# A change to a kernel

A Trainium2 kernel in raw Bass. Each change is traced through the code before it is run; then its result is given, and at the end why.

## The inputs

The reference program's inputs, by name, type and shape:

~~~text
x: float32 [32, 128, 128]
ctx_1024: float32 [32, 120, 128]
fside_BxSxS2_0: float32 [32, 128, 120]
mask_BxSxS2_ik1: int32 [32, 128, 120]
mask_1x1xSxS2_bk1: bool [1, 1, 128, 120]
g_xattn: float32 [2]
g_ffn: float32 [2]
L0_xattn_wq_k: float32 [128, 128]
L0_xattn_wq_b: float32 [128]
L0_xattn_wk_k: float32 [128, 128]
L0_xattn_wk_b: float32 [128]
L0_xattn_wv_k: float32 [128, 128]
L0_xattn_wv_b: float32 [128]
L0_xattn_wo_k: float32 [128, 128]
L0_xattn_wo_b: float32 [128]
L0_ffn_Wg: float32 [128, 8]
L0_ffn_W1: float32 [8, 128, 512]
L0_ffn_b1: float32 [8, 512]
L0_ffn_W2: float32 [8, 512, 128]
L0_ffn_b2: float32 [8, 128]
L1_xattn_w_q: float32 [128, 128]
L1_xattn_b_q: float32 [128]
L1_xattn_w_k: float32 [128, 128]
L1_xattn_b_k: float32 [128]
L1_xattn_w_v: float32 [128, 128]
L1_xattn_b_v: float32 [128]
L1_xattn_w_o: float32 [128, 128]
L1_xattn_b_o: float32 [128]
L1_ffn_Wg: float32 [8, 128]
L1_ffn_W1: float32 [8, 512, 128]
L1_ffn_b1: float32 [8, 512]
L1_ffn_Wo: float32 [128, 256]
L1_ffn_bo: float32 [128]
~~~

## The kernel

This version passes the check below. Parts that the changes do not touch are left out, as marked.

~~~python
from contextlib import ExitStack
import concourse.bass as bass
from concourse import mybir
B, S, S2, D = 32, 128, 120, 128
H = 16
DH = D // H
E = 8
HID0 = 512
HID1 = 256
TOPK = 2
TOKENS = B * S
CAP = -(-TOKENS * TOPK * 105 // (E * 100))
SLOTS = E * CAP
CB = 4
NCH = B // CB
CT = CB * S
CK = CB * S2
RING = 3
RING_Y = 8
# ... lines 20 to 25 left out
SCALE = 1.0 / float(DH) ** 0.5
NEG_ADD = -998244352.0
NEG_SET = -float(2 ** 100)
SKIP = float(2 ** 20)
ALU = mybir.AluOpType
ACT = mybir.ActivationFunctionType
F32 = mybir.dt.float32
F32R = mybir.dt.float32r
BF16 = mybir.dt.bfloat16
I32 = mybir.dt.int32
U32 = mybir.dt.uint32
# ... lines 37 to 50 stand in the diff
R_UP, R_SG, R_GA, R_ACC = 3, 3, 4, 3
UNITS = B * PAIRS_E
class Waits:
    def __init__(self, eng):
        self.eng, self.stood = eng, {}
    def wait_ge(self, sem, value):
        if value > self.stood.get(sem.name, 0):
            self.stood[sem.name] = value
            self.eng.wait_ge(sem, value)
# ... lines 60 to 73 stand in the diff
OUT = dict(project=1, add=2)
def after_slot(j):
    return out_slot(j) + OUT["add"] + 1
SLOTS_MAIN = out_slot(NCH - 1) + 1
SLOTS_ALL = after_slot(NCH - 1) + POST["send"] + CB * TOPK + 1
def step_count(n, k):
    return n * ROUTE_STEPS + k if n < NCH else NCH * ROUTE_STEPS + (n - NCH) * WEIGH_STEPS + k
def flamingo(nc, t, out, scratch):
    top = ExitStack()
    def sem(name):
        return top.enter_context(nc.semaphore(name))
    def sems(name, n):
        return [sem(f"{name}{k}_") for k in range(n)]
    def sb(stack, name, shape, dt=F32):
        return stack.enter_context(nc.sbuf_tensor(name, shape, dt))
# ... lines 89 to 98 left out
    tg_f = sb(top, "tanh_g_ffn", [S, 2])
# ... lines 100 to 106 left out
    xn = sb(top, "xn_rows", [S, 3, CB, D])
    xnT = sb(top, "xn_T", [D, 2, CT])
    stats = sb(top, "ln_stats", [S, 2, CB, 6])
    mv = sb(top, "ln_mean_var", [S, 2, CB, 2])
    rs = sb(top, "ln_rstd", [S, 2, 6, CB])
    slot_w = sb(top, "slot_weight", [S, TOPK, B])
    slot_put = sb(top, "slot_put", [S, TOPK, B], I32)
    slot_get = sb(top, "slot_get", [S, TOPK, B], I32)
    ps = top.enter_context(nc.psum_tensor("psum", [128, 8, 512], F32))
# ... lines 116 to 127 left out
    ixf = sb(top, "r_index_f", [S, TOPK, CB])
    oh = sb(top, "r_onehot", [S, TOPK, CB, E])
    oh_b = sb(top, "r_onehot_sum", [S, CB, E], BF16)
    run_b = sb(top, "r_running", [S, E], BF16)
    run_f = sb(top, "r_running_f", [S, E])
    tot_f = sb(top, "r_chunk_total", [S, E])
    prod = sb(top, "r_prod", [S, TOPK, CB, E])
    pos = sb(top, "r_pos", [S, TOPK, CB])
    keep = sb(top, "r_keep", [S, TOPK, CB])
    dest = sb(top, "r_dest", [S, TOPK, CB])
    tmp = sb(top, "r_tmp", [S, TOPK, CB])
    gate_e = sb(top, "r_gate", [S, 3, CB])
    class Attention:
        def __init__(self, stack, l):
# ... lines 142 to 149 left out
            self.expS = buf("exp", [S, RING_E, 4, S2])
# ... lines 151 to 171 left out
    feed = ExitStack()
    got = sb(feed, "got_rows", [128, RING_Y, TOPK, D])
    xTs = sb(feed, "xn_T_out", [D, CT])
    xT1 = sb(feed, "xn_T1", [D, 2, CT])
    vw = sb(feed, "w1_T", [D, E, 2 * HID1])
    vlast = sb(feed, "w1_last", [D, 2, 2 * HID1])
    vo = sb(feed, "wo_T", [128, 2, D])
    not_last = sb(feed, "not_last", [D, 1])
    vbo = sb(feed, "bo_rows1", [S, D])
    comb = sb(feed, "comb", [S, NCH, CB, E])
    cw = sb(feed, "comb_work", [S, 4, CB, E])
    csum = sb(feed, "comb_sum", [S, 4, CB])
    with ExitStack() as mem:
        att1 = Attention(mem, 1)
    q_flat = qop[:].rearrange("p a b c -> p (a b c)")
    k_flat = kop[:].rearrange("p a b c d -> p (a b c d)")
    def laid(flat, dt, lo, n, width):
        return flat.bitcast(dt)[:, lo:lo + n * width].rearrange("p (s n) -> p s n", s=n)
    sg, ga, acc = (laid(q_flat, F32, lo * CT, n, CT) for lo, n in ((0, R_SG), (R_SG, R_GA), (R_SG + R_GA, R_ACC)))
    total, gT = (laid(k_flat, F32, lo * CT, 2, HID1) for lo in (2 * E + 4, 2 * E + 5))
    atts = (att0, att1)
    q_dram, k_dram = (scratch[n] for n in ("q", "k"))
    S_BANKS, T_BANKS, BANK_AV = (0, 1, 2), (3, 4), 5
# ... lines 195 to 197 left out
    ld_first, ld_w, ld_rows = sem("ld_first"), sem("ld_w"), sems("ld_rows", 2)
    const, kop_zero, spread0 = sem("const"), sem("kop_zero"), sem("spread0")
    spare_in = sem("spare_rows")
    cols_done, tanh_done, bo_done, run0 = sem("cols"), sem("tanh"), sem("bo"), sem("r_run0")
    ln_stats, ln_aggr, ln_pow, ln_rstd = sems("ln_stats", 2), sems("ln_aggr", 2), sems("ln_pow", 2), sems("ln_rstd", 2)
    ln_norm, ln_T, ln_Tout = sems("ln_norm", 2), sems("ln_T", 2), sems("ln_Tout", 2)
    mm_q, q_proj, q_part, q_left, q_out, q_in = sem("mm_q"), sem("q_proj"), sem("q_part"), sem("q_left"), sem("q_out"), sems("q_in", RING)
    mm_k, k_proj, k_part, k_left, k_out, k_in = sem("mm_k"), sem("k_proj"), sem("k_part"), sem("k_left"), sem("k_out"), sems("k_in", RING)
    x_bias, mm_v, v_done = sem("x_bias"), sem("mm_v"), sem("v_rows")
    mask_in, neg_done, group_in = sem("mask"), sem("neg"), sems("group", 2)
    score, row_max, exp_done, turned, taken_v, taken_a = sem("score"), sem("row_max"), sem("exp"), sem("exp_turned"), sem("exp_T_v"), sem("exp_T_a")
    inverse, inv_spread, inv_T, inv_rows, v_spread, av, o_T, mm_o, x_new = sem("inverse"), sem("spread_inv"), sem("inv_T"), sem("inv_rows"), sem("spread_v"), sem("av"), sem("o_T"), sem("out_project"), sem("x_new")
    mm_gate, mm_rank, rt, r_exp, zeroed, scatter = sem("gate_mm"), sem("rank_mm"), sem("r_step"), sem("r_exp"), sem("zero_slots"), sems("scatter", 2)
    ld_w2, ld_e, e_in, e_T, e_T_high, e_T_low = sem("ld_w2"), sems("ld_e", 2), sems("xe_in", 3), sem("e_T"), sem("e_T_high"), sem("e_T_low")
    e_w, e_up, e_gelu, e_down, e_y, y_out = sem("e_w"), sem("e_up"), sem("e_gelu"), sem("e_down"), sem("e_y"), sems("y_out", 3)
    gather, combine, ld_bo1, vbo_done = sems("gather", RING_Y), sem("combine"), sem("ld_bo1"), sem("f_bo")
    c_exp, f_xT, xT_out, xT_in, ld_last, f_less, ld_b1 = sem("c_exp"), sem("f_xT"), sem("xT_out"), sems("xT_in", 2), sems("ld_last", 2), sem("f_less"), sem("ld_b1")
    ld_f1, not_last_done, f_wh, f_wl, f_xh, f_xl = sem("ld_f1"), sem("not_last"), sem("f_wh"), sem("f_wl"), sem("f_xh"), sem("f_xl")
    f_up, f_sig, f_gated, f_sum, f_total = sem("f_up"), sem("f_sig"), sem("f_gated"), sem("f_sum"), sem("f_total")
    f_turn, f_gT, f_out, f_x, out_sem = sem("f_turn"), sem("f_gT"), sem("f_out"), sem("f_x"), sem("out")
    def wait_rows(on, c):
        if c == 0:
            on.wait_ge(ld_first, 96)
        else:
            on.wait_ge(ld_rows[min(c, 2) - 1], 32)
    def wait_x(on, l, c):
        if l == 0:
            wait_rows(on, c)
        else:
            on.wait_ge(combine, 2 * CB * (c + 1))
# ... lines 228 to 231 left out
    def group_rows(n):
        full_, part_ = divmod(JOBS[n][2], 128)
        return full_, part_
    def wait_taken(on, G):
        if G < 0:
            return
        l, (u, r) = G // (4 * B), divmod(G % (4 * B), 4)
# ... lines 239 to 249 left out
    def of_unit(w):
        i, p = divmod(w, PAIRS_E)
        c, b = divmod(i, CB)
        return i, c, b, p
    def row_behind(w, lag, at):
        i, p = divmod(w, PAIRS_E)
        return i - lag if p == at and 0 <= i - lag < B else None
    def tensor_program(pe):
        on = Waits(pe)
# ... lines 259 to 268 left out
        def turn_rows(who, n):
            bank = misc(("T", who, n), ln_Tout[who], n + 1)
            on.wait_ge(ld_first, 96)
            on.wait_ge(ln_norm[who], CB * (n + 1))
            for b in range(CB):
                ins = pe.transpose(bank[:, b * S:(b + 1) * S], xn[:, ln_slot(who, n), b, :], ident[:, :])
            ins.then_inc(ln_T[who], 1)
# ... lines 276 to 279 left out
        def project_k(C):
            l, c = divmod(C, NCH)
# ... lines 282 to 285 left out
        def project_v(C):
            l, c = divmod(C, NCH)
# ... lines 288 to 290 left out
            for b in range(CB):
                ins = pe.matmul(bank[0:S2, b * D:(b + 1) * D], ctxT[:, (c * CB + b) * S2:(c * CB + b + 1) * S2], wv[:, l, :], start=True, stop=True)
            ins.then_inc(mm_v, 1)
        def scores(l, i, r):
            U, (c, b) = l * B + i, divmod(i, CB)
# ... lines 296 to 302 left out
            pe.matmul(bank, ident_b, atts[l].neg[:, k, bb:bb + 1, :].broadcast_to([S, 4, S2]), start=True, stop=False)
            for u in range(2):
                pt = 2 * r + u
                ins = pe.matmul(bank[:, 2 * u:2 * u + 2, :], qop[:, C % RING, pt, b * S:(b + 1) * S],
                                kop[:, C % RING, pt, :, b * S2:(b + 1) * S2], start=False, stop=(u == 1))
            ins.then_inc(score, 1)
        def turn_exps(l, i, r):
            G = 4 * (l * B + i) + r
            on.wait_ge(exp_done, G + 1)
            wait_taken(on, G - 2)
            for u in range(4):
                ins = pe.transpose(ps[0:S2, T_BANKS[G % 2], u * S:(u + 1) * S], atts[l].expS[:, G % RING_E, u, :], ident[:, :])
            ins.then_inc(turned, 1)
        def weighted_sums(l, i):
# ... lines 317 to 322 left out
            for g in range(4):
                for j in range(4):
                    h, rows = 4 * j + g, slice(32 * j, 32 * j + 32)
                    ins = pe.matmul(sums[rows], vx[:, k2, h * 32:(h + 1) * 32], atts[l].expT[:, k2, h, :], start=(g == 0), stop=(g == 3), skip_group_check=True)
            ins.then_inc(av, 1)
# ... lines 328 to 332 left out
        def out_project(l, c):
# ... lines 334 to 336 left out
            for b in range(CB):
                ins = pe.matmul(bank[:, b * D:(b + 1) * D], atts[l].oT[:, (CB * c + b) % RING_O, :], wo[:, l, :], start=True, stop=True)
            ins.then_inc(mm_o, 1)
        def gate_logits(n):
            bank = misc(("gate", n), rt, step_count(n, 1))
            on.wait_ge(ln_Tout[1], n + 1)
            for b in range(CB):
                ins = pe.matmul(bank[:, b * E:(b + 1) * E], xnT[:, 1, b * S:(b + 1) * S], wg[:, n // NCH, :], start=True, stop=True)
            ins.then_inc(mm_gate, 1)
        def ranks(n):
            bank = misc(("rank", n), rt, step_count(n, 10))
            on.wait_ge(run0, 2)
            on.wait_ge(rt, step_count(n, 8))
            for b in range(CB):
                srcs = [(tri_b, oh_b[:, b, :])] + [(ones_b, oh_b[:, j, :]) for j in range(b)] + [(ones_b, run_b[:, :])]
                for s_, (lhs, rhs) in enumerate(srcs):
                    ins = pe.matmul(bank[:, b * E:(b + 1) * E], lhs, rhs, start=(s_ == 0), stop=(s_ == len(srcs) - 1))
            ins.then_inc(mm_rank, 1)
        def behind(l, s):
            for P in range(1, NCH + 2):
                o, at = s - start_slot(P), prep_at(P)
                if o == at["k_project"] and (l == 0 or 1 < P < NCH):
                    project_k(l * NCH + P)
                if o == at["turn"] and P < NCH:
                    turn_rows(0, l * NCH + P)
                if o == at["q_project"] and P < NCH:
                    project_q(l * NCH + P)
            for j in range(NCH):
# ... lines 365 to 367 left out
                if o == POST["turn"]:
                    turn_rows(1, n)
                if o == POST["gate"]:
                    gate_logits(n)
                if o == POST["ranks"] and l == 0:
                    ranks(n)
        def attention(l):
# ... lines 375 to 380 left out
            for s in range(SLOTS_MAIN):
                i, r = divmod(s, 4)
                if i < B:
                    scores(l, i, r)
                if 0 <= s - LAG_TURN < 4 * B:
                    turn_exps(l, *divmod(s - LAG_TURN, 4))
                if (s - LAG_ROWS) % 4 == 0 and 0 <= s - LAG_ROWS < 4 * B:
                    turn_inverse(l, (s - LAG_ROWS) // 4)
                if (s - LAG_SUM) % 4 == 0 and 0 <= s - LAG_SUM < 4 * B:
# ... lines 390 to 393 left out
        def e_turn(n):
# ... lines 395 to 397 left out
            for s_ in range(-(-w // 128)):
                r_ = min(128, w - 128 * s_)
                ins = pe.transpose(bank[:, s_ * 128:s_ * 128 + r_], xe[0:r_, n % 3, s_, :], ident[0:r_, 0:r_])
            ins.then_inc(e_T, 1)
        def e_ups(n):
# ... lines 403 to 406 left out
            for q in range(NC0):
                bank, wc = ps[:, H_BANKS[q], 0:w], slice(q * 128, (q + 1) * 128)
# ... lines 409 to 412 left out
        def e_downs(n):
# ... lines 414 to 417 left out
            for s_ in range(-(-w // 128)):
                r_ = min(128, w - 128 * s_)
                for q in range(NC0):
                    ins = pe.matmul(bank[0:r_, s_ * D:(s_ + 1) * D], hT[:, n % 2, q, s_ * 128:s_ * 128 + r_], w2[:, e_, q, :],
                                    start=(q == 0), stop=(q == NC0 - 1))
            ins.then_inc(e_down, 1)
# ... lines 424 to 436 left out
        def ups1(w):
            i, c, b, p = of_unit(w)
            rows = slice(b * S, (b + 1) * S)
# ... lines 440 to 454 left out
        def turn1(i):
            bank = misc(("turn", i), f_gT, i + 1)
            on.wait_ge(f_total, i + 1)
            for hc in range(2):
                ins = pe.transpose(bank[:, hc * S:(hc + 1) * S], total[:, i % 2, hc * 128:(hc + 1) * 128], ident[:, :])
            ins.then_inc(f_turn, 1)
        def down1(i):
# ... lines 462 to 464 left out
            for hc in range(2):
                ins = pe.matmul(bank[:, 0:D], gT[:, i % 2, hc * S:(hc + 1) * S], vo[:, hc, :], start=(hc == 0), stop=(hc == 1))
            ins.then_inc(f_out, 1)
# ... lines 468 to 485 left out
    def scalar_program(act):
        on = Waits(act)
        def take_turned(who, n):
# ... lines 489 to 493 left out
            if who and n >= NCH:
                on.wait_ge(not_last_done, 1)
                on.wait_ge(xT_out, 16 * (n - NCH))
                act.activation(xTs[:, :], ps[:, bank_of[("T", who, n)], :], ACT.Identity, bias=ident[:, D - 1:D], scale=not_last[:, 0:1]).then_inc(f_xT, 1)
            act.copy(xnT[:, who, :], ps[:, bank_of[("T", who, n)], :]).then_inc(ln_Tout[who], 1)
        def take_projected(k, C):
# ... lines 500 to 504 left out
            act.activation(f, ps[:, bank_of[("k" if k else "q", C)], 0:CK if k else CT], ACT.Identity, bias=cols[:, 2 * l + k:2 * l + k + 1],
# ... lines 506 to 511 left out
        def make_gates():
            on.wait_ge(ld_w, 128)
            act.activation(tg_x[:, :], g_in[:, 0:2], ACT.Tanh).then_inc(tanh_done, 1)
            act.activation(tg_f[:, :], g_in[:, 2:4], ACT.Tanh).then_inc(tanh_done, 1)
        def exps(l, i, r):
            U = l * B + i
            G = 4 * U + r
            on.wait_ge(row_max, G + 1)
            on.wait_ge(turned, G - RING_E + 1)
            on.wait_ge(inverse, U - 1)
            for u in range(4):
                h = 4 * r + u
                ins = act.activation(atts[l].expS[:, G % RING_E, u, :], ps[:, S_BANKS[G % 3], u * S2:(u + 1) * S2], ACT.Exp,
                                     bias=atts[l].shift[:, i % 2, h:h + 1], accum_out=atts[l].den[:, i % 2, h:h + 1])
            ins.then_inc(exp_done, 1)
        def take_exps(l, i, r):
            U = l * B + i
            on.wait_ge(turned, 4 * U + r + 1)
            on.wait_ge(av, U - 1)
            act.copy(atts[l].expT[:, i % 2, 4 * r:4 * r + 4, :], ps[0:S2, T_BANKS[(4 * U + r) % 2], :].rearrange("p (h q) -> p h q", h=4)).then_inc(taken_a, 1)
# ... lines 532 to 536 left out
        def early(l, s):
            if (s - LAG_ROWS) % 4 == 1 and 0 < s - LAG_ROWS < 4 * B:
                take_inverse(l, (s - LAG_ROWS) // 4)
            for P in range(1, NCH + 2):
                o, C, at = s - start_slot(P), l * NCH + P, prep_at(P)
                if (l == 0 or 1 < P < NCH) and o == at["k_take"]:
                    take_projected(1, C)
                if P < NCH and o == at["turned"]:
                    take_turned(0, C)
                if P < NCH and o == at["q_take"]:
                    take_projected(0, C)
            for j in range(NCH):
                if s - after_slot(j) == POST["turned"]:
                    take_turned(1, l * NCH + j)
        def behind(l, s):
            for P in range(1, NCH + 2):
                o, C, at = s - start_slot(P), l * NCH + P, prep_at(P)
                if (l == 0 or 1 < P < NCH) and o == at["k_part0"]:
                    part0(1, C)
                if P < NCH and o == at["q_part0"]:
                    part0(0, C)
            for j in range(NCH):
                o, n = s - after_slot(j), l * NCH + j
                if l == 0 and o == POST["exp"]:
                    on.wait_ge(rt, step_count(n, 7))
                    act.activation(gate_e[:, 1, :], gate_e[:, 0, :], ACT.Exp).then_inc(r_exp, 1)
                if l == 1 and o == POST["exp"]:
                    on.wait_ge(rt, step_count(n, 8))
                    act.activation(cw[:, 1], cw[:, 0], ACT.Exp).then_inc(c_exp, 1)
                    act.activation(csum[:, 1, :], csum[:, 0, :], ACT.Exp).then_inc(c_exp, 1)
        def attention(l):
# ... lines 568 to 570 left out
            take_turned(0, l * NCH)
            if l == 0:
                make_gates()
            take_projected(0, l * NCH)
            part0(0, l * NCH)
# ... lines 576 to 585 stand in the diff
            on.wait_ge(e_T, n + 1)
            on.wait_ge(e_up, NC0 * (n - 1))
            act.copy(xeh[:, n % 2, 0:w], ps[:, TURN_BANKS[n % 2], 0:w]).then_inc(e_T_high, 1)
        def e_gelus(n):
            e_, a, w = JOBS[n]
            on.wait_ge(ld_w2, 32)
            on.wait_ge(e_down, n - 1)
            for q in range(NC0):
                on.wait_ge(e_up, NC0 * n + q + 1)
                act.activation(hT[:, n % 2, q, 0:w], ps[:, H_BANKS[q], 0:w], ACT.Gelu_apprx_tanh, bias=b1[:, e_, q:q + 1]).then_inc(e_gelu, 1)
# ... lines 596 to 610 left out
        def expert1(w):
# ... lines 612 to 627 left out
            if i_turn is not None:
                on.wait_ge(f_turn, i_turn + 1)
                on.wait_ge(f_out, i_turn - 1)
                act.copy(gT[:, i_turn % 2, :], ps[:, bank_of[("turn", i_turn)], 0:2 * S]).then_inc(f_gT, 1)
# ... lines 632 to 643 left out
    def vector_program(dve):
        on = Waits(dve)
        def stat_rows(who, n, l, c):
            st, m_v = stats[:, who], mv[:, who]
            if who == 0:
                wait_x(on, l, c)
            else:
                on.wait_ge(x_new, l * NCH + c + 1)
            on.wait_ge(ln_aggr[who], CB * n)
# ... lines 653 to 672 stand in the diff
            on.wait_ge(v_spread, CB * (C - 1))
            dve.tensor_tensor(v_rows[:, C % 2], ps[0:S2, bank_of[("v", C)], :].rearrange("p (b d) -> p b d", b=CB),
                              bv[0:S2, l:l + 1, :].broadcast_to([S2, CB, D]), ALU.add).then_inc(v_done, 1)
        def maxima(l, i, r):
            U = l * B + i
            G = 4 * U + r
# ... lines 679 to 682 left out
        def take_exps(l, i, r):
            U, (c, b) = l * B + i, divmod(i, CB)
            dst, src = atts[l].expT[:, i % 2, 4 * r:4 * r + 4, :], ps[0:S2, T_BANKS[(4 * U + r) % 2], :].rearrange("p (h q) -> p h q", h=4)
            on.wait_ge(turned, 4 * U + r + 1)
            on.wait_ge(av, U - 1)
            if l == 0:
                on.wait_ge(group_in[c % 2], 16 * (c // 2 + 1))
                dve.tensor_tensor(dst, src, att0.gT[:, c % 2, b:b + 1, :].broadcast_to([S2, 4, S]), ALU.mult).then_inc(taken_v, 1)
            else:
                dve.tensor_copy(dst, src).then_inc(taken_v, 1)
# ... lines 693 to 697 left out
        def scale(l, i):
# ... lines 699 to 702 left out
            dve.tensor_tensor(atts[l].oT[:, i % RING_O, :], ps[:, BANK_AV, 0:S], atts[l].rden[:, i % 2, :], ALU.mult).then_inc(o_T, 1)
        def add_out(l, c):
            C = l * NCH + c
            xs = x[:, c * CB:(c + 1) * CB, :]
            on.wait_ge(mm_o, C + 1)
            on.wait_ge(x_bias, CB * (C + 1))
            dve.scalar_tensor_tensor(xs, ps[:, bank_of[("o", C)], :].rearrange("p (b d) -> p b d", b=CB), tg_x[:, l:l + 1], xs, ALU.mult, ALU.add).then_inc(x_new, 1)
        def take_logits(n):
            on.wait_ge(mm_gate, n + 1)
            on.wait_ge(rt, step_count(n, 0))
            dve.tensor_copy(lg[:], ps[:, bank_of[("gate", n)], 0:CB * E].rearrange("p (b e) -> p b e", b=CB)).then_inc(rt, 1)
        def top_two(n):
            on.wait_ge(rt, step_count(n, 1))
            for b in range(CB):
                ins = dve.max(mx8[:, b, :], lg[:, b, :])
            ins.then_inc(rt, 1)
            on.wait_ge(rt, step_count(n, 2))
            for b in range(CB):
                ins = dve.max_index(ix8[:, b, :], mx8[:, b, :], lg[:, b, :])
            ins.then_inc(rt, 1)
        def one_hot(n):
            on.wait_ge(rt, step_count(n, 3))
            dve.tensor_copy(ixf[:], ix8[:, :, 0:TOPK].rearrange("p b k -> p k b")).then_inc(rt, 1)
            on.wait_ge(rt, step_count(n, 4))
            on.wait_ge(ld_w, 128)
            for j in range(TOPK):
                dve.tensor_tensor(oh[:, j], iota8[:].rearrange("p (o e) -> p o e", o=1).broadcast_to([S, CB, E]),
                                  ixf[:, j, :].rearrange("p (b o) -> p b o", o=1).broadcast_to([S, CB, E]), ALU.is_equal).then_inc(rt, 1)
        def choose_sum(n):
            dve.tensor_tensor(gate_e[:, 0, :], mx8[:, :, 1], mx8[:, :, 0], ALU.subtract).then_inc(rt, 1)
            on.wait_ge(rt, step_count(n, 6))
            dve.tensor_tensor(oh_b[:], oh[:, 0], oh[:, 1], ALU.add).then_inc(rt, 1)
        def take_ranks(n):
            on.wait_ge(mm_rank, n + 1)
            for j in range(TOPK):
                dve.tensor_tensor(prod[:, j], oh[:, j], ps[:, bank_of[("rank", n)], 0:CB * E].rearrange("p (b e) -> p b e", b=CB), ALU.mult).then_inc(rt, 1)
        def positions(n):
            on.wait_ge(rt, step_count(n, 10))
            dve.tensor_reduce(pos[:], prod[:], AX_X, ALU.add).then_inc(rt, 1)
            dve.tensor_reduce(tot_f[:], oh_b[:].rearrange("p b e -> p e b"), AX_X, ALU.add).then_inc(rt, 1)
            on.wait_ge(r_exp, n + 1)
            dve.tensor_scalar(gate_e[:, 2, :], gate_e[:, 1, :], 1.0, None, ALU.add).then_inc(rt, 1)
            on.wait_ge(rt, step_count(n, 11))
            dve.tensor_scalar(keep[:], pos[:], float(CAP), None, ALU.is_lt).then_inc(rt, 1)
            dve.scalar_tensor_tensor(dest[:], ixf[:], float(CAP), pos[:], ALU.mult, ALU.add).then_inc(rt, 1)
            on.wait_ge(rt, step_count(n, 12))
# ... lines 749 to 770 stand in the diff
            on.wait_ge(rt, step_count(n, 0))
            dve.tensor_tensor(csum[:, 0, :], mx8[:, :, 1], mx8[:, :, 0], ALU.subtract).then_inc(rt, 1)
        def combination(c):
            n = NCH + c
            second = csum[:, 1, :].rearrange("p (b o) -> p b o", o=1).broadcast_to([S, CB, E])
            inverse = csum[:, 3, :].rearrange("p (b o) -> p b o", o=1).broadcast_to([S, CB, E])
            on.wait_ge(c_exp, 2 * c + 2)
            dve.tensor_reduce(csum[:, 2, :], cw[:, 1], AX_X, ALU.add).then_inc(rt, 1)
            on.wait_ge(rt, step_count(n, 9))
            dve.scalar_tensor_tensor(csum[:, 2, :], csum[:, 2, :], EPS_GATE, csum[:, 1, :], ALU.mult, ALU.add).then_inc(rt, 1)
            on.wait_ge(rt, step_count(n, 10))
            dve.tensor_scalar(csum[:, 2, :], csum[:, 2, :], 1.0, None, ALU.add).then_inc(rt, 1)
            on.wait_ge(rt, step_count(n, 11))
            dve.reciprocal(csum[:, 3, :], csum[:, 2, :]).then_inc(rt, 1)
            dve.tensor_tensor(cw[:, 2], oh[:, 1], second, ALU.mult).then_inc(rt, 1)
            on.wait_ge(rt, step_count(n, 13))
# ... lines 787 to 802 stand in the diff
            on.wait_ge(combine, 2 * i + 1)
            dve.scalar_tensor_tensor(x[:, i, :], got[:, i % RING_Y, 1, :], slot_w[:, 1, i:i + 1], x[:, i, :], ALU.mult, ALU.add).then_inc(combine, 1)
        def early(l, s):
            if 0 < s < 16 * NCH and s % 16 == 13 and s // 16 + 1 < NCH:
                take_v(l * NCH + s // 16 + 1)
            for c in range(NCH):
                if s - out_slot(c) == OUT["add"]:
                    add_out(l, c)
                if s - after_slot(c) == POST["logits"]:
                    take_logits(l * NCH + c)
                if l == 0 and s - after_slot(c) == POST["take_ranks"]:
                    take_ranks(c)
        def behind(l, s):
            for P in range(1, NCH):
                o, C, at = s - start_slot(P), l * NCH + P, prep_at(P)
                if l == 1 and P == 2 and -5 <= o < -1:
                    add_y(CB * P + o + 5)
                if l == 1 and P > 2 and o in (-8, -6, -4, -2):
# ... lines 821 to 834 stand in the diff
                    one_hot(n)
                    if l == 0:
                        choose_sum(n)
                    else:
                        top_exponents(j)
# ... lines 840 to 852 stand in the diff
                early(l, s)
                if i < B:
                    maxima(l, i, r)
                if (s - LAG_INV) % 4 == 0 and 0 <= s - LAG_INV < 4 * B:
                    invert(l, (s - LAG_INV) // 4)
                if 0 <= s - LAG_TURN < 4 * B and (l == 0 or (s - LAG_TURN) % 4 < 3):
                    take_exps(l, *divmod(s - LAG_TURN, 4))
                if (s - LAG_O) % 4 == 0 and 0 <= s - LAG_O < 4 * B:
                    scale(l, (s - LAG_O) // 4)
                behind(l, s)
        def split_low0(e_):
# ... lines 864 to 867 left out
            dve.tensor_tensor(w1l[:, e_ % 2], w1[:, e_], w1h[:, e_ % 2].bitcast(F32), ALU.subtract).then_inc(e_w, 1)
        def e_low(n):
            w = JOBS[n][2]
            on.wait_ge(e_T_high, n + 1)
            dve.tensor_tensor(xel[:, n % 2, 0:w], ps[:, TURN_BANKS[n % 2], 0:w], xeh[:, n % 2, 0:w].bitcast(F32), ALU.subtract).then_inc(e_T_low, 1)
        def e_take(n):
# ... lines 874 to 878 left out
            ins = dve.tensor_tensor(yb[:, n % 3, 0:full_, :], y3[:, 0:full_, :], b2[:, e_:e_ + 1, :].broadcast_to([128, full_, D]), ALU.add)
            if part_:
                ins = dve.tensor_tensor(yb[0:part_, n % 3, full_, :], y3[0:part_, full_, :], b2[0:part_, e_, :], ALU.add)
            ins.then_inc(e_y, 1)
# ... lines 883 to 894 left out
        def low_weights(e_):
            on.wait_ge(f_wh, e_ + 1)
            dve.tensor_tensor(vl[:, e_, :], vw[:, e_, :], vh[:, e_, :].bitcast(F32), ALU.subtract).then_inc(f_wl, 1)
        def low_rows(c):
            on.wait_ge(f_xh, c + 1)
            dve.tensor_tensor(xl[:, c % 2, :], xT1[:, c % 2, :], xh[:, c % 2, :].bitcast(F32), ALU.subtract).then_inc(f_xl, 1)
        def take_out(i):
            on.wait_ge(f_out, i + 1)
            on.wait_ge(rt, step_count(NCH + i // CB, WEIGH_STEPS))
            dve.scalar_tensor_tensor(x[:, i, :], ps[:, bank_of[("down", i)], 0:D], tg_f[:, 1:2], x[:, i, :], ALU.mult, ALU.add).then_inc(f_x, 1)
        def expert1(w):
# ... lines 906 to 915 left out
            if w < UNITS:
                on.wait_ge(f_sig, w + 1)
                on.wait_ge(rt, step_count(NCH + c, 15))
# ... lines 919 to 925 left out
                for k in range(2):
                    half = slice(k * HID1, (k + 1) * HID1)
                    dve.scalar_tensor_tensor(dst[:, half], ps[:, 2 * (w % R_UP) + k, 0:HID1], comb[:, c, b, 2 * p + k:2 * p + k + 1],
                                             sg[:, w % R_SG, half], ALU.mult, ALU.mult).then_inc(f_gated, 1)
            i_down = row_behind(w, 2, 1)
            if i_down is not None:
                take_out(i_down)
        on.wait_ge(ld_first, 96)
        for j in (0, 2):
            dve.tensor_scalar(cols[:, j:j + 1], cols[:, j:j + 1], SCALE, None, ALU.mult).then_inc(cols_done, 1)
# ... lines 936 to 942 stand in the diff
        on.wait_ge(ld_w, 128)
        take_v(0)
        attention(0)
        for s in range(SLOTS_MAIN, SLOTS_ALL):
            early(0, s)
            behind(0, s)
        experts0()
        on.wait_ge(ld_bo1, 16)
        dve.tensor_scalar(vbo[:], vbo[:], tg_f[:, 1:2], None, ALU.mult).then_inc(vbo_done, 1)
        dve.tensor_scalar(not_last[:], ident[:, D - 1:D], -1.0, 1.0, ALU.mult, ALU.add).then_inc(not_last_done, 1)
# ... lines 953 to 959 stand in the diff
        for s in range(SLOTS_MAIN, SLOTS_ALL):
            early(1, s)
            behind(1, s)
            expert1(s - SLOTS_MAIN)
        for w in range(SLOTS_ALL - SLOTS_MAIN, UNITS + 2 * PAIRS_E):
            expert1(w)
    def gpsimd_program(pool):
        on = Waits(pool)
        def clear_ring(r):
            pool.memset(kop[:, r].rearrange("p a b c -> p (a b c)").bitcast(U32), 0).then_inc(kop_zero, 1)
        def powers(who, n):
            r_s, m_v = rs[:, who], mv[:, who]
            on.wait_ge(const, 1)
            on.wait_ge(ln_aggr[who], CB * (n + 1))
            on.wait_ge(ln_norm[who], CB * n)
# ... lines 975 to 983 stand in the diff
                on.wait_ge(scatter[n % 2], 128 * (n // 2))
            else:
# ... lines 986 to 992 stand in the diff
            on.wait_ge(v_done, l * NCH + c + 1)
            on.wait_ge(spread0, 1)
            on.wait_ge(av, U - 1)
            pool.tensor_copy(bass.AP(dst.tensor, dst.offset, [list(dst.ap[0]), [128, 4], [40, 4], [1, DH]]), v.rearrange("p (j g d) -> p j g d", j=4, g=4)).then_inc(v_spread, 1)
        def spread_inverse(l, i):
# ... lines 998 to 1000 left out
            pool.tensor_copy(atts[l].invs[:, i % 2], atts[l].inv[:, i % 2, :].rearrange("p (h o) -> p h o", o=1).broadcast_to([S, H, DH])).then_inc(inv_spread, 1)
        def left0(k, C):
            f, p, dram_out, part, left = split_of(k, C)
            on.wait_ge(part, 2 * C + 1)
            pool.tensor_tensor(f, f, p[:, 0, :], ALU.subtract).then_inc(left, 1)
# ... lines 1006 to 1009 left out
        def left1(k, C):
            f, p, dram_out, part, left = split_of(k, C)
            on.wait_ge(part, 2 * C + 2)
            pool.tensor_tensor(p[:, 2, :], f, p[:, 1, :], ALU.subtract).then_inc(left, 1)
        def add_bias(C):
            l, c = divmod(C, NCH)
            on.wait_ge(ln_norm[0], CB * (C + 1))
            on.wait_ge(bo_done, 2)
            for b in range(CB):
                pool.tensor_tensor(x[:, c * CB + b, :], x[:, c * CB + b, :], bo[:, l, :], ALU.add).then_inc(x_bias, 1)
        def masks(c):
            on.wait_ge(mask_in, 16 * (c + 1))
            on.wait_ge(score, 16 * (c - 1))
            pool.tensor_scalar(att0.neg[:, c % 2], att0.m_in[:], -NEG_ADD, NEG_ADD, ALU.mult, ALU.add).then_inc(neg_done, 1)
# ... lines 1024 to 1035 stand in the diff
            on.wait_ge(combine, 2 * (i - RING_Y) + 2)
            pool.indirect_dma_start(got[:, i % RING_Y, j, :], None, scratch["y"][:, :], bass.IndirectOffsetOnAxis(slot_get[:, j, i:i + 1], 0),
                                    bounds_check=SLOTS - 1, oob_is_err=True).then_inc(gather[i % RING_Y], 16)
        def behind(l, s):
            for P in range(1, NCH + 2):
                o, C, at = s - start_slot(P), l * NCH + P, prep_at(P)
                if l == 1 and 2 < P < NCH and -16 <= o < -8:
                    bring(CB * P + (o + 16) // 2, o % 2)
                if l == 0 or 1 < P < NCH:
                    if o == at["k_left0"]:
                        left0(1, C)
                    if o == at["k_part1"]:
                        part1(1, C)
                    if o == at["k_left1"]:
                        left1(1, C)
                if P < NCH:
                    if o == at["power"]:
                        powers(0, C)
                    if o == at["norm"]:
                        normalise_rows(0, C, P)
                    if o == at["q_left0"]:
                        left0(0, C)
                    if o == at["q_part1"]:
                        part1(0, C)
                    if o == at["q_left1"]:
                        left1(0, C)
                    if o == at["bias"]:
# ... lines 1063 to 1066 left out
                clear_ring(2)
            if l == 0 and s % 16 == 12 and s // 16 + 1 < NCH:
                masks(s // 16 + 1)
            for j in range(NCH):
                o = s - after_slot(j)
                if o == POST["power"]:
# ... lines 1073 to 1078 stand in the diff
            for s in range(SLOTS_MAIN):
                i, r = divmod(s, 4)
                if r == 1 and i < B:
                    spread_v(l, i)
                if (s - LAG_INV) % 4 == 0 and 0 <= s - LAG_INV < 4 * B:
                    spread_inverse(l, (s - LAG_INV) // 4)
                behind(l, s)
        def less_last(e_):
            on.wait_ge(ld_f1, 32)
            on.wait_ge(ld_last[e_ % 2], 16 * (e_ // 2 + 1))
            pool.tensor_tensor(vw[:, e_, :], vw[:, e_, :], vlast[:, e_ % 2, :], ALU.subtract).then_inc(f_less, 1)
        def expert1(w):
# ... lines 1091 to 1093 left out
            if p > 0:
# ... lines 1095 to 1097 left out
                pool.tensor_tensor(acc[:, i % R_ACC, :], acc[:, i % R_ACC, :], ga[:, m % R_GA, :], ALU.add).then_inc(f_sum, 1)
            if p == PAIRS_E - 1:
                on.wait_ge(f_sum, (PAIRS_E - 1) * (i + 1))
                on.wait_ge(f_turn, i - 1)
                pool.tensor_tensor(total[:, i % 2, :], acc[:, i % R_ACC, 0:HID1], acc[:, i % R_ACC, HID1:2 * HID1], ALU.add).then_inc(f_total, 1)
# ... lines 1103 to 1141 left out
    def sync_program(sp):
        on = Waits(sp)
# ... lines 1144 to 1150 left out
        def part_out(k, C, slot, part, count, same):
# ... lines 1152 to 1154 left out
            src = p[:, part:part + 1, :].broadcast_to([D, count, width]) if same else p[:, part:part + count, :]
            if C >= NCH:
                on.wait_ge((k_in if k else q_in)[(C - NCH) % RING], 32 * ((C - NCH) // RING + 1))
            sp.dma_start((k_dram if k else q_dram)[c][:, slot:slot + count, :], src).then_inc(dram_out, 16)
        def parts_out(k, C, p):
# ... lines 1160 to 1164 left out
            slot, part, count, same = (((0, 0, 3, True), (3, 1, 2, True), (5, 2, 1, True)) if k else
                                       ((5, 0, 1, False), (3, 0, 2, False), (0, 0, 3, False)))[p]
            part_out(k, C, slot, part, count, same)
# ... lines 1168 to 1185 left out
        def load_masks(c):
            sl = slice(c * CB, (c + 1) * CB)
            on.wait_ge(neg_done, c)
            sp.dma_start(att0.m_in[:], t["mask0"][:, sl, :]).then_inc(mask_in, 16)
# ... lines 1190 to 1192 left out
        def zero_slots(k):
            flat = scratch["xe"].rearrange("n d -> (n d)")
            at = k * 128 * 1024
            w = min(1024, (SLOTS * D - at) // 128)
            sp.dma_start(flat[at:at + w * 128].rearrange("(p n) -> p n", p=128), t["zero_rows"][:, 0:w]).then_inc(zeroed, 16)
# ... lines 1198 to 1211 left out
        def behind(l, s):
            for c in range(NCH):
                if l == 1 and s - after_slot(c) == POST["turned"] + 1:
# ... lines 1215 to 1219 left out
            if l == 0 and s >= 16 and s - 16 < -(-SLOTS // 1024):
                zero_slots(s - 16)
            for P in range(1, NCH + 2):
                o, C, at = s - start_slot(P), l * NCH + P, prep_at(P)
                with_k, with_q = l == 0 or 1 < P < NCH, P < NCH
                if with_k and o in at["k_out"]:
                    parts_out(1, C, at["k_out"].index(o))
                if with_q and o in at["q_out"]:
                    parts_out(0, C, at["q_out"].index(o))
                if with_q and o == at["q_fetch"]:
                    fetch_q(C)
                if with_k and o == at["k_fetch"]:
# ... lines 1232 to 1244 left out
        def expert1(w):
            c, at = divmod(w, PAIRS_E * CB)
            if at == 8 and c + 2 < NCH:
                fetch_xT(c + 2)
            if at == 12 and c > 0:
# ... lines 1250 to 1312 left out
        sp.dma_start(vbo[:], t["f1_bo"].partition_broadcast(S)).then_inc(ld_bo1, 16)
# ... lines 1314 to 1334 left out
def kernel(**inputs):
# ... lines 1336 to 1377 left out
    scratch = {
        "q": nc.dram_tensor("scratch_q", (NCH, D, 6, CT), BF16, kind="Internal").ap(),
        "k": nc.dram_tensor("scratch_k", (NCH, D, 6, CK), BF16, kind="Internal").ap(),
        "xe": nc.dram_tensor("scratch_xe", (SLOTS, D), F32, kind="Internal").ap(),
# ... lines 1382 to 1387 left out
~~~

## The check

Each version is built for the chip and then run in the instruction-level simulator with its race detector on. The run must end, and the outputs must be finite and agree with the reference within bounds. A version can fail by a data race, a semaphore race, a deadlock, NaN or inf, wrong values, a read of memory that it has not written, or a refusal by the build. The simulator fills memory that was never written with NaN and refuses most reads of bytes that still belong to an earlier tile.

## Change 1, to the kernel above

~~~diff
--- before.py
+++ after.py
@@ -37,14 +37,14 @@
 U8 = mybir.dt.uint8
 AX_X = mybir.AxisListType.X
 RING_O = 8
-RING_E = 3
+RING_E = 4
 NC0 = HID0 // 128
 GW = 3 * 128
 GROUPS = [(a, min(GW, CAP - a)) for a in range(0, CAP, GW)]
 NG = len(GROUPS)
 JOBS = [(e, a, w) for e in range(E) for a, w in GROUPS]
 NJ = len(JOBS)
-LAG_TURN, LAG_INV, LAG_ROWS, LAG_SUM, LAG_O = 2, 5, 7, 8, 9
+LAG_TURN, LAG_INV, LAG_ROWS, LAG_SUM, LAG_O = 3, 6, 8, 9, 10
 ROUTE_STEPS = 25
 WEIGH_STEPS = 17
 PAIRS_E = E // 2
@@ -60,14 +60,14 @@
 def start_slot(P):
     return {1: 0, 2: 5}.get(P, 16 * (P - 2))
 NEAR = dict(k_project=0, k_take=1, k_part0=1, k_left0=1, k_part1=2, k_left1=2, k_out=(1, 2, 3), k_fetch=12,
-            stat=0, power=1, rstd=2, norm=3, turn=4, turned=5, bias=8,
+            stat=0, power=1, norm=3, turn=4, turned=5, bias=8,
             q_project=5, q_take=6, q_part0=6, q_left0=6, q_part1=7, q_left1=7, q_out=(6, 7, 8), q_fetch=12)
 FAR = dict(k_project=0, k_take=1, k_part0=2, k_left0=3, k_part1=3, k_left1=4, k_out=(5, 7, 9), k_fetch=16,
-           stat=0, power=2, rstd=4, norm=6, turn=10, turned=11, bias=10,
+           stat=0, power=2, norm=5, turn=10, turned=11, bias=10,
            q_project=14, q_take=15, q_part0=16, q_left0=17, q_part1=17, q_left1=18, q_out=(19, 21, 23), q_fetch=26)
 def prep_at(P):
     return NEAR if P == 1 else FAR
-POST = dict(stat=0, power=2, rstd=4, norm=6, turn=10, turned=11, gate=14, logits=15, top=16, one_hot=17, exp=18,
+POST = dict(stat=0, power=2, norm=5, turn=10, turned=11, gate=14, logits=15, top=16, one_hot=17, exp=18,
             ranks=21, take_ranks=22, positions=23, slots=24, send=26, weigh=22, add_bo=23)
 def out_slot(c):
     return 4 * (CB * c + CB - 1) + LAG_O
@@ -576,10 +576,10 @@
             for s in range(SLOTS_MAIN):
                 i, r = divmod(s, 4)
                 early(l, s)
+                if l == 1 and r == (LAG_TURN + 3) % 4 and 0 <= s - LAG_TURN < 4 * B:
+                    take_exps(l, *divmod(s - LAG_TURN, 4))
                 if i < B:
                     exps(l, i, r)
-                if l == 1 and r == (LAG_TURN + 3) % 4 and 0 <= s - LAG_TURN < 4 * B:
-                    take_exps(l, *divmod(s - LAG_TURN, 4))
                 behind(l, s)
         def e_high(n):
             w = JOBS[n][2]
@@ -653,20 +653,9 @@
             for b in range(CB):
                 dve.bn_stats(st[:, b, :], x[:, c * CB + b, :]).then_inc(ln_stats[who], 1)
             on.wait_ge(ln_stats[who], CB * (n + 1))
-            on.wait_ge(ln_rstd[who], 4 * n)
+            on.wait_ge(ln_norm[who], CB * n)
             for b in range(CB):
                 dve.bn_aggr(m_v[:, b, :], st[:, b, :]).then_inc(ln_aggr[who], 1)
-        def rstd(who, n):
-            r_s, m_v = rs[:, who], mv[:, who]
-            y, t_, r, m_r = (r_s[:, j, :] for j in range(4))
-            on.wait_ge(ln_pow[who], 2 * n + 2)
-            dve.tensor_tensor(t_, y, y, ALU.mult).then_inc(ln_rstd[who], 1)
-            on.wait_ge(ln_rstd[who], 4 * n + 1)
-            dve.scalar_tensor_tensor(t_, r_s[:, 4, :], -0.5, t_, ALU.mult, ALU.mult).then_inc(ln_rstd[who], 1)
-            on.wait_ge(ln_rstd[who], 4 * n + 2)
-            dve.scalar_tensor_tensor(r, t_, 1.5, y, ALU.add, ALU.mult).then_inc(ln_rstd[who], 1)
-            on.wait_ge(ln_rstd[who], 4 * n + 3)
-            dve.scalar_tensor_tensor(m_r, m_v[:, :, 0], -1.0, r, ALU.mult, ALU.mult).then_inc(ln_rstd[who], 1)
         def take_v(C):
             l = C // NCH
             on.wait_ge(mm_v, C + 1)
@@ -749,22 +738,6 @@
             dve.tensor_tensor(run_f[:], run_f[:], tot_f[:], ALU.add).then_inc(rt, 1)
             on.wait_ge(rt, step_count(n, 13))
             dve.reciprocal(gate_e[:, 0, :], gate_e[:, 2, :]).then_inc(rt, 1)
-        def slots(n):
-            sl = slice(n * CB, (n + 1) * CB)
-            on.wait_ge(rt, step_count(n, 15))
-            dve.tensor_scalar(slot_get[:, :, sl], dest[:], float(SLOTS - 1), None, ALU.min).then_inc(rt, 1)
-            dve.tensor_scalar(tmp[:], keep[:], -SKIP, SKIP, ALU.mult, ALU.add).then_inc(rt, 1)
-            on.wait_ge(rt, step_count(n, 16))
-            dve.tensor_copy(run_b[:], run_f[:]).then_inc(rt, 1)
-            on.wait_ge(rt, step_count(n, 17))
-            dve.tensor_tensor(gate_e[:, 1, :], gate_e[:, 1, :], gate_e[:, 0, :], ALU.mult).then_inc(rt, 1)
-            on.wait_ge(rt, step_count(n, 19))
-            dve.tensor_tensor(slot_put[:, :, sl], dest[:], tmp[:], ALU.add).then_inc(rt, 1)
-            on.wait_ge(rt, step_count(n, 22))
-            dve.tensor_scalar(tmp[:], keep[:], tg_f[:, 0:1], None, ALU.mult).then_inc(rt, 1)
-            on.wait_ge(rt, step_count(n, 23))
-            for j in range(TOPK):
-                dve.tensor_tensor(slot_w[:, j, sl], gate_e[:, j, :], tmp[:, j, :], ALU.mult).then_inc(rt, 1)
         def top_exponents(c):
             n = NCH + c
             dve.tensor_tensor(cw[:, 0], lg[:], mx8[:, :, 0:1].broadcast_to([S, CB, E]), ALU.subtract).then_inc(rt, 1)
@@ -787,16 +760,8 @@
             dve.tensor_tensor(cw[:, 3], cw[:, 2], oh[:, 0], ALU.add).then_inc(rt, 1)
             on.wait_ge(rt, step_count(n, 14))
             dve.tensor_tensor(comb[:, c], cw[:, 3], inverse, ALU.mult).then_inc(rt, 1)
-        def add_bo(c):
-            n = NCH + c
             on.wait_ge(rt, step_count(n, 15))
             dve.tensor_reduce(csum[:, 0, :], comb[:, c], AX_X, ALU.add).then_inc(rt, 1)
-            on.wait_ge(rt, step_count(n, 16))
-            on.wait_ge(ln_norm[1], CB * (n + 1))
-            on.wait_ge(vbo_done, 1)
-            for b in range(CB):
-                ins = dve.scalar_tensor_tensor(x[:, c * CB + b, :], vbo[:], csum[:, 0, b:b + 1], x[:, c * CB + b, :], ALU.mult, ALU.add)
-            ins.then_inc(rt, 1)
         def add_y(i):
             on.wait_ge(gather[i % RING_Y], 32 * (i // RING_Y + 1))
             dve.scalar_tensor_tensor(x[:, i, :], got[:, i % RING_Y, 0, :], slot_w[:, 0, i:i + 1], x[:, i, :], ALU.mult, ALU.add).then_inc(combine, 1)
@@ -821,14 +786,10 @@
                     add_y(CB * P + (o + 8) // 2)
                 if o == at["stat"]:
                     stat_rows(0, C, l, P)
-                if o == at["rstd"]:
-                    rstd(0, C)
             for j in range(NCH):
                 o, n = s - after_slot(j), l * NCH + j
                 if o == POST["stat"]:
                     stat_rows(1, n, l, j)
-                if o == POST["rstd"]:
-                    rstd(1, n)
                 if o == POST["top"]:
                     top_two(n)
                 if o == POST["one_hot"]:
@@ -840,13 +801,9 @@
                 if l == 0:
                     if o == POST["positions"]:
                         positions(n)
-                    if o == POST["slots"]:
-                        slots(n)
                 else:
                     if o == POST["weigh"]:
                         combination(j)
-                    if o == POST["add_bo"]:
-                        add_bo(j)
         def attention(l):
             for s in range(SLOTS_MAIN):
                 i, r = divmod(s, 4)
@@ -936,7 +893,6 @@
         dve.memset(run_b[:], 0.0).then_inc(run0, 1)
         dve.memset(run_f[:], 0.0).then_inc(run0, 1)
         stat_rows(0, 0, 0, 0)
-        rstd(0, 0)
         on.wait_ge(tanh_done, 2)
         for l in range(2):
             dve.tensor_scalar(bo[:, l, :], bo[:, l, :], tg_x[:, l:l + 1], None, ALU.mult).then_inc(bo_done, 1)
@@ -953,7 +909,6 @@
         for i in range(CB):
             add_y(i)
         stat_rows(0, NCH, 1, 0)
-        rstd(0, NCH)
         for i in range(CB, 2 * CB):
             add_y(i)
         attention(1)
@@ -975,9 +930,16 @@
             pool.tensor_scalar(r_s[:, 4, :], m_v[:, :, 1], EPS_LN, None, ALU.add).then_inc(ln_pow[who], 1)
             on.wait_ge(ln_pow[who], 2 * n + 1)
             pool.tensor_tensor(r_s[:, 0, :], r_s[:, 4, :], half_c[:, :], ALU.pow).then_inc(ln_pow[who], 1)
+            y, t_, r = (r_s[:, j, :] for j in range(3))
+            on.wait_ge(ln_pow[who], 2 * n + 2)
+            pool.tensor_tensor(t_, y, y, ALU.mult).then_inc(ln_rstd[who], 1)
+            on.wait_ge(ln_rstd[who], 3 * n + 1)
+            pool.scalar_tensor_tensor(t_, r_s[:, 4, :], -0.5, t_, ALU.mult, ALU.mult).then_inc(ln_rstd[who], 1)
+            on.wait_ge(ln_rstd[who], 3 * n + 2)
+            pool.scalar_tensor_tensor(r, t_, 1.5, y, ALU.add, ALU.mult).then_inc(ln_rstd[who], 1)
         def normalise_rows(who, n, c):
             slot, r_s = ln_slot(who, n), rs[:, who]
-            on.wait_ge(ln_rstd[who], 4 * (n + 1))
+            on.wait_ge(ln_rstd[who], 3 * (n + 1))
             if who == 0:
                 on.wait_ge(ln_T[0], n)
             elif n < NCH:
@@ -986,7 +948,7 @@
                 on.wait_ge(scatter[n % 2], 128 * (NCH // 2))
                 on.wait_ge(ln_T[1], n - 1)
             for b in range(CB):
-                pool.tensor_scalar(xn[:, slot, b, :], x[:, c * CB + b, :], r_s[:, 2, b:b + 1], r_s[:, 3, b:b + 1], ALU.mult, ALU.add).then_inc(ln_norm[who], 1)
+                pool.tensor_scalar(xn[:, slot, b, :], x[:, c * CB + b, :], mv[:, who, b, 0:1], r_s[:, 2, b:b + 1], ALU.subtract, ALU.mult).then_inc(ln_norm[who], 1)
         def spread_v(l, i):
             U, (c, b) = l * B + i, divmod(i, CB)
             dst, v = vx[:, i % 2, :], v_rows[:, c % 2, b, :]
@@ -1024,12 +986,36 @@
         def one_mask():
             on.wait_ge(mask_in, 16 * (NCH + 1))
             pool.tensor_scalar(att1.neg[:, 0, 0, :], att1.m_in[:], NEG_SET, None, ALU.mult).then_inc(neg_done, 1)
+        def slots(n):
+            sl = slice(n * CB, (n + 1) * CB)
+            on.wait_ge(rt, step_count(n, 15))
+            pool.tensor_scalar(slot_get[:, :, sl], dest[:], float(SLOTS - 1), None, ALU.min).then_inc(rt, 1)
+            pool.tensor_scalar(tmp[:], keep[:], -SKIP, SKIP, ALU.mult, ALU.add).then_inc(rt, 1)
+            on.wait_ge(rt, step_count(n, 16))
+            pool.tensor_copy(run_b[:], run_f[:]).then_inc(rt, 1)
+            on.wait_ge(rt, step_count(n, 17))
+            pool.tensor_tensor(gate_e[:, 1, :], gate_e[:, 1, :], gate_e[:, 0, :], ALU.mult).then_inc(rt, 1)
+            on.wait_ge(rt, step_count(n, 19))
+            pool.tensor_tensor(slot_put[:, :, sl], dest[:], tmp[:], ALU.add).then_inc(rt, 1)
+            on.wait_ge(rt, step_count(n, 22))
+            pool.tensor_scalar(tmp[:], keep[:], tg_f[:, 0:1], None, ALU.mult).then_inc(rt, 1)
+            on.wait_ge(rt, step_count(n, 23))
+            for j in range(TOPK):
+                pool.tensor_tensor(slot_w[:, j, sl], gate_e[:, j, :], tmp[:, j, :], ALU.mult).then_inc(rt, 1)
         def send(c, m):
             b, j = divmod(m, TOPK)
             on.wait_ge(rt, step_count(c, 22))
             on.wait_ge(zeroed, 16 * -(-SLOTS // 1024))
             pool.indirect_dma_start(scratch["xe"][:, :], bass.IndirectOffsetOnAxis(slot_put[:, j, c * CB + b:c * CB + b + 1], 0),
                                     xn[:, ln_slot(1, c), b, :], None, bounds_check=SLOTS - 1, oob_is_err=False).then_inc(scatter[c % 2], 16)
+        def add_bo(c):
+            n = NCH + c
+            on.wait_ge(rt, step_count(n, 16))
+            on.wait_ge(ln_norm[1], CB * (n + 1))
+            on.wait_ge(vbo_done, 1)
+            for b in range(CB):
+                ins = pool.scalar_tensor_tensor(x[:, c * CB + b, :], vbo[:], csum[:, 0, b:b + 1], x[:, c * CB + b, :], ALU.mult, ALU.add)
+            ins.then_inc(rt, 1)
         def bring(i, j):
             wait_y_out(on, NJ)
             on.wait_ge(rt, step_count(NCH - 1, ROUTE_STEPS))
@@ -1073,6 +1059,10 @@
                     powers(1, l * NCH + j)
                 if o == POST["norm"]:
                     normalise_rows(1, l * NCH + j, j)
+                if l == 0 and o == POST["slots"]:
+                    slots(j)
+                if l == 1 and o == POST["add_bo"]:
+                    add_bo(j)
                 if l == 0 and 0 <= o - POST["send"] < CB * TOPK:
                     send(j, o - POST["send"])
         def attention(l):
~~~

### Trace

1. The diff, hunk by hunk.
- Constants: RING_E 3 to 4 (expS ring), all LAGs up by one, and `rstd` gone from NEAR, FAR and POST, with norm at 5 in FAR and POST.
- Scalar attention: the layer-1 `take_exps` moves ahead of `exps`.
- Vector `stat_rows`: the wait before bn_aggr is now on ln_norm; `rstd` is removed.
- Vector `slots` is removed. The csum reduction joins `combination`; `add_bo` is removed. Their call sites go too.
- Pool `powers`: gains three ops on rs rows 0, 1, 2, 4, counted by ln_rstd.
- Pool `normalise_rows`: waits for 3 per chunk and reads mv directly.
- Pool gains `slots` and `add_bo`, which increment `rt`.

2. expS ring. `exps` waits `turned, G - RING_E + 1`. For G=4 that is turned >= 1, so the transpose of G=0 is done before slot 0 is rewritten. G=3 waits for 0. For G=127 it is turned >= 124, covering G=123, the previous user of slot 3. Growth is 4*120*4 = 1920 bytes per partition for each attention buffer. The other buffers are partly left out, so a total cannot be formed. The ring closes.

3. Lags. Do the reorders form a cycle? Layer-1 scalar `take_exps` fires when r == (3+3)%4 = 2; at s=6, s-3=3 gives (0,3), and the vector engine takes remainders 0 to 2. All four are covered. It waits for `turned` 132, which PE issues at slot 6 after scores of slot 6. Those scores need only older exps, as S_BANKS has three banks. `exps` at slot 4i waits for inverse U-1, belonging to unit i-2, issued at 4(i-2)+6 = 4i-2. `spread_v` at 4i+1 waits for av of unit i-2, issued by PE at 4(i-2)+9 = 4i+1, which needs nothing from the later spread. No printed cycle appears. The misc bank allocator is left out.

4. Layer-norm counts. Three increments per chunk: for n=0, waits of 1, 2 and then 3 in `normalise_rows`; for n=1, waits of 4, 5 and 6. t_ is written after ln_pow 2n+2, so both row 4 and y have completed. r is written after 3n+2. Every Pool read of a Pool result thus carries a wait. The old fourth product, -mean*r, is replaced by (x - mean) * r, the same value.

5. Who guards mv? Pool now reads mv[:, who, b, 0:1] in normalise n. The next bn_aggr (n+1) waits `ln_norm[who], CB * (n+1)`, all four reads of chunk n. For n=0 the wait is 0, with no earlier reader. Layer 1, n=8: ln_norm[0] >= 32, the last normalise of layer 0. Pool's own overwrite of rs waits for ln_norm CB*n. Stat for P=2 at slot 5 needs norm of P=1 at Pool slot 3, which waits for ln_rstd[0] >= 6 and ln_T[0] >= 1. Closed, with no deadlock.

6. `add_bo`. Layer-1 steps: take_logits 1, top_two 2 and 3, one_hot 4 to 6, top_exponents 7 and 8, combination 9, 10, 11, 12, 13, 14, 15, and the csum reduction 16. Pool waits for 16 and increments to 17 = WEIGH_STEPS. The vector engine adds nothing until `take_logits` of the next chunk, which waits `step_count(n+1, 0)`, including the 17th. `take_out` waits for WEIGH_STEPS before touching x. One writer at a time here; closed. All its operands are in SBUF, so the Pool ban on PSUM is not met. The Trainium skill does not list Pool's scalar_tensor_tensor.

7. `slots`: count rt for n=0. take_logits 1; top_two 2, 3; one_hot 4, 5, 6; choose_sum 7, 8; take_ranks 9, 10; positions: pos 11, total 12, gate_e[2] 13, keep 14, dest 15, run_f 16, reciprocal 17. Previously the same engine went on from 18 to 25, so each number named one instruction. Now Pool issues those eight.

8. Can Pool's increments arrive before the vector engine's 16 and 17? Pool's gate is `on.wait_ge(rt, step_count(n, 15))`. That is met when dest completes. It does not cover `dve.tensor_tensor(run_f[:], run_f[:], tot_f[:], ALU.add).then_inc(rt, 1)`, nor the reciprocal after it. Pool then issues slot_get and tmp, each with `.then_inc(rt, 1)`. With rt at 15, slot_get's increment brings 16 and tmp's brings 17 even if neither vector instruction has finished.

9. What do those values release? `on.wait_ge(rt, step_count(n, 16))` stands before `pool.tensor_copy(run_b[:], run_f[:])`, and can be met by Pool's own slot_get increment while run_f is still being written. `step_count(n, 17)` stands before the product that reads gate_e[:, 0, :], which the reciprocal writes; tmp's increment can meet that. Is there another Pool wait on a vector event in between? None: `Waits` only drops waits already passed, and the slot numbers (positions 23, slots 24) are emission order within each queue. The Trainium skill's architecture overview states that engines run in parallel and synchronize only through semaphores.

10. Does the same ambiguity recur? For n=1 the values are 40, 41 and 42, with the same shape; for n=7, 190, 191 and 192. Wait 19 can likewise be met by a mixture: 15 plus slot_get, tmp, run_b and the product, or the vector pair plus two Pool ops. `send` waits for 22, which could also be a different mixture, though slot_put itself would need its increment. In practice the vector ops are short and may well finish first, so the values may stay right; the ordering is nevertheless not established.

11. Weighing. The ring, lags, layer norm and `add_bo` close by their waits. The fault is `rt` at 16 and 17, where two engines increment one semaphore concurrently and a wait cannot tell whose increment met it. It exists in every chunk of layer 0. It has a data-race side on run_f and gate_e, but the counter itself is ambiguous first: Pool's increment from slot_get is unordered with the vector increments while waits on `rt` are pending. The forecast is a semaphore race report, with a data race as the next most likely name. An unseen space or operand refusal is less likely.

Verdict before the run: it fails with a semaphore race (chance of passing: 10 in 100).

### Result

The version was refused by the build.

~~~text
ValueError: I-12561: Engine Pool is invalid for TensorScalarPtr instruction. Must be DVE. A scalar_tensor_tensor runs only on the Vector engine (DVE), and the compiler refuses the program. Use nc.vector.scalar_tensor_tensor
  line 1375, in kernel: flamingo(nc, t, out, scratch)
  line 1321, in flamingo: block.gpsimd(gpsimd_program)
  line 1099, in gpsimd_program: powers(0, 0)
  line 937, in powers: pool.scalar_tensor_tensor(t_, r_s[:, 4, :], -0.5, t_, ALU.mult, ALU.mult).then_inc(ln_rstd[who], 1)
~~~

## Trying a fix

The build stops at `powers(0, 0)`: it says a `scalar_tensor_tensor` runs only on the Vector engine, and the change placed two in Pool's `powers`. Pool's new `add_bo` holds a third. The products and the sum in `powers` can be written with `tensor_tensor` and `tensor_scalar`: y*y, times row 4, times -0.5 plus 1.5, times y. That makes four dependent steps, so `ln_rstd` must count 4 per chunk. `add_bo` scales `vbo` by `csum` before adding, and a split form would need a scratch buffer, so this one instruction's routine goes back to the Vector engine. Steps 8 and 9 of the trace also hold: after `rt` 15, Pool's increments from `slot_get` and `tmp` can stand in for the sum into `run_f` and the reciprocal. Pool must therefore wait for 17, after which only Pool increments up to 25.

~~~diff
--- before.py
+++ after.py
@@ -763,4 +763,12 @@
             on.wait_ge(rt, step_count(n, 15))
             dve.tensor_reduce(csum[:, 0, :], comb[:, c], AX_X, ALU.add).then_inc(rt, 1)
+        def add_bo(c):
+            n = NCH + c
+            on.wait_ge(rt, step_count(n, 16))
+            on.wait_ge(ln_norm[1], CB * (n + 1))
+            on.wait_ge(vbo_done, 1)
+            for b in range(CB):
+                ins = dve.scalar_tensor_tensor(x[:, c * CB + b, :], vbo[:], csum[:, 0, b:b + 1], x[:, c * CB + b, :], ALU.mult, ALU.add)
+            ins.then_inc(rt, 1)
         def add_y(i):
             on.wait_ge(gather[i % RING_Y], 32 * (i // RING_Y + 1))
@@ -805,4 +813,6 @@
                     if o == POST["weigh"]:
                         combination(j)
+                    if o == POST["add_bo"]:
+                        add_bo(j)
         def attention(l):
             for s in range(SLOTS_MAIN):
@@ -934,11 +944,13 @@
             on.wait_ge(ln_pow[who], 2 * n + 2)
             pool.tensor_tensor(t_, y, y, ALU.mult).then_inc(ln_rstd[who], 1)
-            on.wait_ge(ln_rstd[who], 3 * n + 1)
-            pool.scalar_tensor_tensor(t_, r_s[:, 4, :], -0.5, t_, ALU.mult, ALU.mult).then_inc(ln_rstd[who], 1)
-            on.wait_ge(ln_rstd[who], 3 * n + 2)
-            pool.scalar_tensor_tensor(r, t_, 1.5, y, ALU.add, ALU.mult).then_inc(ln_rstd[who], 1)
+            on.wait_ge(ln_rstd[who], 4 * n + 1)
+            pool.tensor_tensor(t_, r_s[:, 4, :], t_, ALU.mult).then_inc(ln_rstd[who], 1)
+            on.wait_ge(ln_rstd[who], 4 * n + 2)
+            pool.tensor_scalar(t_, t_, -0.5, 1.5, ALU.mult, ALU.add).then_inc(ln_rstd[who], 1)
+            on.wait_ge(ln_rstd[who], 4 * n + 3)
+            pool.tensor_tensor(r, t_, y, ALU.mult).then_inc(ln_rstd[who], 1)
         def normalise_rows(who, n, c):
             slot, r_s = ln_slot(who, n), rs[:, who]
-            on.wait_ge(ln_rstd[who], 3 * (n + 1))
+            on.wait_ge(ln_rstd[who], 4 * (n + 1))
             if who == 0:
                 on.wait_ge(ln_T[0], n)
@@ -989,5 +1001,5 @@
         def slots(n):
             sl = slice(n * CB, (n + 1) * CB)
-            on.wait_ge(rt, step_count(n, 15))
+            on.wait_ge(rt, step_count(n, 17))
             pool.tensor_scalar(slot_get[:, :, sl], dest[:], float(SLOTS - 1), None, ALU.min).then_inc(rt, 1)
             pool.tensor_scalar(tmp[:], keep[:], -SKIP, SKIP, ALU.mult, ALU.add).then_inc(rt, 1)
@@ -1009,12 +1021,4 @@
             pool.indirect_dma_start(scratch["xe"][:, :], bass.IndirectOffsetOnAxis(slot_put[:, j, c * CB + b:c * CB + b + 1], 0),
                                     xn[:, ln_slot(1, c), b, :], None, bounds_check=SLOTS - 1, oob_is_err=False).then_inc(scatter[c % 2], 16)
-        def add_bo(c):
-            n = NCH + c
-            on.wait_ge(rt, step_count(n, 16))
-            on.wait_ge(ln_norm[1], CB * (n + 1))
-            on.wait_ge(vbo_done, 1)
-            for b in range(CB):
-                ins = pool.scalar_tensor_tensor(x[:, c * CB + b, :], vbo[:], csum[:, 0, b:b + 1], x[:, c * CB + b, :], ALU.mult, ALU.add)
-            ins.then_inc(rt, 1)
         def bring(i, j):
             wait_y_out(on, NJ)
@@ -1062,6 +1066,4 @@
                 if l == 0 and o == POST["slots"]:
                     slots(j)
-                if l == 1 and o == POST["add_bo"]:
-                    add_bo(j)
                 if l == 0 and 0 <= o - POST["send"] < CB * TOPK:
                     send(j, o - POST["send"])
~~~

No printed Pool line keeps a `scalar_tensor_tensor`, and each dependent step in `powers` has its own count. With the wait at 17, Pool issues 18 to 25 alone and the next `take_logits` waits for 25. `add_bo` again takes 17 in the weighing. The rounding of the layer norm changes only slightly. What remains is the left-out bank allocator under the shifted lags, and left-out waits that the first refusal kept from being tried. Chance of passing: 66 in 100.

The patched version was refused by the build.

~~~text
AssertionError: tensor_tensor on nc.gpsimd: an integer add needs in0, in1 and out of one dtype, got dt.float32, dt.float32 and dt.int32 (neuron-cc: NCC_EBIR028 "Integer TensorTensor operation add requires matching dtypes for all operands"); convert first, or use nc.vector.tensor_tensor
  line 1109, in gpsimd_program: attention(0)
  line 1077, in attention: behind(l, s)
  line 1067, in behind: slots(j)
  line 1011, in slots: pool.tensor_tensor(slot_put[:, :, sl], dest[:], tmp[:], ALU.add).then_inc(rt, 1)
~~~

### A second try, on top of the first

The first refusal is gone: `powers` builds, and the build now stops in `slots`, at a fault the first one hid. `slots` was written for the Vector engine. On Pool, `slot_put = dest + tmp` is an add with `dest` and `tmp` in float32 and `slot_put` in int32, and the message asks there for one dtype throughout an integer add. The change set this off by moving the line. The repair here adds in float32 and converts afterwards: the sum goes into `tmp`, and a `tensor_copy` converts it. Pool needs a wait between the two, since the second reads the first's result. A separate semaphore `put_sum`, one count per chunk, supplies it and leaves `rt` as it was: the copy makes count 22, for which `send` and the next write of `tmp` wait. The other printed Pool `tensor_tensor` lines with visible types write no integer.

~~~diff
--- before.py
+++ after.py
@@ -199,4 +199,5 @@
     const, kop_zero, spread0 = sem("const"), sem("kop_zero"), sem("spread0")
     spare_in = sem("spare_rows")
+    put_sum = sem("put_sum")
     cols_done, tanh_done, bo_done, run0 = sem("cols"), sem("tanh"), sem("bo"), sem("r_run0")
     ln_stats, ln_aggr, ln_pow, ln_rstd = sems("ln_stats", 2), sems("ln_aggr", 2), sems("ln_pow", 2), sems("ln_rstd", 2)
@@ -1009,5 +1010,7 @@
             pool.tensor_tensor(gate_e[:, 1, :], gate_e[:, 1, :], gate_e[:, 0, :], ALU.mult).then_inc(rt, 1)
             on.wait_ge(rt, step_count(n, 19))
-            pool.tensor_tensor(slot_put[:, :, sl], dest[:], tmp[:], ALU.add).then_inc(rt, 1)
+            pool.tensor_tensor(tmp[:], dest[:], tmp[:], ALU.add).then_inc(put_sum, 1)
+            on.wait_ge(put_sum, n + 1)
+            pool.tensor_copy(slot_put[:, :, sl], tmp[:]).then_inc(rt, 1)
             on.wait_ge(rt, step_count(n, 22))
             pool.tensor_scalar(tmp[:], keep[:], tg_f[:, 0:1], None, ALU.mult).then_inc(rt, 1)
~~~

All operands of the add are now float32, and the conversion is a plain copy. The sums are whole numbers below 2^24, so they stay exact. `slots` still adds eight to `rt`, and `tmp` is rewritten only after 22, which the copy that reads it raises. One more semaphore should fit. The build has not yet reached Pool's layer 1, nor the run the simulator, so the bank allocator under the new lags and left-out waits stay open. Chance of passing: 66 in 100.

The patched version passed the check.

The patched version passes the simulator's check and was not run on a chip. It cures both build refusals and keeps the layer-norm arithmetic and `slots` on Pool. It gives up one part: `add_bo` is back on the Vector engine. The wait for 17 closes the ambiguity of `rt` by the count, but no run tested that line alone. It also holds `slot_get`, which needs only 15. The left-out waits remain unread.

## Why change 1 failed

Two rules of the build decide the case, both taken from its messages. A fused `scalar_tensor_tensor` belongs to the Vector engine alone. An integer add by `tensor_tensor` on Pool takes operands of one type only. Before the change, `rstd`, `add_bo` and `slots` all stood on `dve`, where the build accepted the fused form and the add of two float32 operands into an int32 output.

On a chip. The build refuses this version, so no program exists and nothing reaches a chip.

The trace in hindsight. Step 6 met the deciding question, whether Pool can issue `scalar_tensor_tensor`, and dropped it after checking only PSUM. Step 4 counted the increments of the two calls in `powers` without asking it. The printed passing kernel gave the warning: every printed `scalar_tensor_tensor` in it is a `dve` call, while Pool computes with `tensor_tensor`, `tensor_scalar` and `tensor_copy`. Step 11 ranked a refusal as less likely, although a refusal comes before any race.

Step 7 counted the eight moved increments of `slots` and did not look at types. `slot_put` is declared with `I32`, while `dest` and `tmp` take the default float32. The second refusal rests on that.

Steps 8 and 9 trace a sound further fault, which never ran: the build refused the one version that holds it, before the simulator could see it. The patched version moves that wait to 17.

Step 10 is wrong about 22. `slots` itself waits for 22 before its sixth increment, and up to that wait exactly 17 vector and 5 Pool increments have been issued in the chunk, so no other mixture reaches it. `send` comes after `slots` in the same queue, so its wait for 22 has already been passed.

To carry over. When work moves from the Vector engine to Pool, check each moved instruction for legality on Pool, its kind and its operand types, before counting semaphores. A fused operation that the kernel issues only on `dve`, such as `scalar_tensor_tensor`, and an add that converts to an integer output need that check first.
